# A change to a kernel

A Trainium2 kernel in raw Bass. Each change is traced through the code before it is run; then its result is given, and at the end why.

## The inputs

The reference program's inputs, by name, type and shape:

~~~text
x: float32 [16, 112, 512]
ctx_2048: float32 [16, 375, 512]
mask_BxSxS2_ff0: float32 [16, 112, 375]
L0_xattn_Wq: float32 [512, 512]
L0_xattn_bq: float32 [512]
L0_xattn_Wk: float32 [512, 512]
L0_xattn_bk: float32 [512]
L0_xattn_Wv: float32 [512, 512]
L0_xattn_bv: float32 [512]
L0_ffn_w_up_q: int32 [2048, 512]
L0_ffn_w_up_scale: float32 [2048, 8]
L0_ffn_b_up: float32 [2048]
L0_ffn_w_up_lora_a: float32 [512, 16]
L0_ffn_w_up_lora_b: float32 [16, 2048]
L0_ffn_w_down_q: int32 [512, 2048]
L0_ffn_w_down_scale: float32 [512, 32]
L0_ffn_b_down: float32 [512]
L0_ffn_w_down_lora_a: float32 [2048, 16]
L0_ffn_w_down_lora_b: float32 [16, 512]
~~~

## The kernel

This version passes the check below. Parts that the changes do not touch are left out, as marked.

~~~python
from contextlib import ExitStack
import concourse.bass as bass
from concourse import mybir
ALU = mybir.AluOpType
ACT = mybir.ActivationFunctionType
F32 = mybir.dt.float32
F32R = mybir.dt.float32r
I32 = mybir.dt.int32
P = 128
B, S, E = 16, 112, 512
CTX = 263
KEYS = S + CTX
KPAD = KEYS + 1
VROWS = 3 * P - S
H, R = 2048, 16
KT_E = E // P
GB = 4
GS = GB * S
GROUPS = B // GB
HT = H // P
CHUNK = 512
TILES = B * S // P
CT = CHUNK // P
FULL = TILES // CT
REST = TILES - FULL * CT
EPS = 1e-5
SCALE = float(E) ** -0.5
ZERO_POINT = 7.5
EARLY = 2
PASSES = ((0, 0), (0, 1), (1, 0))
def build(nc, x, mask, ctx_k, ctx_v, w_qkv, b_qk, b_v, up_q, up_s, b_up, down_q, down_s, b_down,
          lora, y_mid, y_mid_rows, out):
    with ExitStack() as ctx:
        base = nc.sbuf_base
        class Map:
            def __init__(self, at):
                self.at = at
            def sb(self, name, shape, dt):
                size = 4
                for n in shape[1:]:
                    size *= n
                t = nc.alloc_sbuf_tensor_at(name, shape, dt, offset=self.at)
                self.at += (size + 31) // 32 * 32
                return t
        base = (base + 31) // 32 * 32
        m = Map(base)
        ident = m.sb("ident", [P, P], F32)
# ... lines 48 to 70 left out
        xT = [m.sb(f"xT{h}", [P, KT_E, GS], F32R) for h in range(2)]
# ... lines 72 to 76 left out
        wv_split = [m.sb(f"wv_split{h}", [P, KT_E, E], F32R) for h in range(2)]
# ... lines 78 to 91 left out
        m = Map(phase_at)
        q_int = m.sb("q_int", [P, 2, 2, E], I32)
        w_real = m.sb("w_real", [P, 2, 2, E], F32)
        up_w = [[m.sb(f"up_w{n}_{h}", [P, KT_E, P], F32R) for h in range(2)] for n in range(EARLY)]
        down_w = [[m.sb(f"down_w{n}_{h}", [P, E], F32R) for h in range(2)] for n in range(EARLY)]
        assert m.at <= rows_at
        m = Map(rows_at)
# ... lines 99 to 101 left out
        assert m.at <= rest_at - 4 * GB * E
        y_in = Map(rest_at - 4 * GB * E).sb("y_in", [P, CT, E], F32)
        m = Map(rest_at)
        hid_high.append(m.sb("hid_high1", [P, CHUNK], F32R))
        hid_low = [m.sb(f"hid_low{n}", [P, CHUNK], F32R) for n in range(2)]
        hidT = [hid_high, hid_low]
        for n in range(EARLY, HT):
            up_w.append([m.sb(f"up_w{n}_{h}", [P, KT_E, P], F32R) for h in range(2)])
            down_w.append([m.sb(f"down_w{n}_{h}", [P, E], F32R) for h in range(2)])
        assert m.at <= nc.sbuf_usable_end, m.at
        ps = ctx.enter_context(nc.psum_tensor("ps", [P, 8, 512], F32))
        QK, LN_T, V_NEW, SCORES, P_T, AV = 0, 2, 3, 4, 5, 6
        LORA_UP, LORA_DOWN, HID, ACC = 0, 1, 3, (5, 6, 7, 2)
        Z_FIRST, Z_LATER = (7, 2), (0, 1)
        def sem(name):
            return ctx.enter_context(nc.semaphore(name))
        s_x = [sem(f"s_x{n}") for n in range(GB)]
        s_xres = [sem(f"s_xres{n}") for n in range(2)]
        s_kctx = [sem(f"s_kctx{n}") for n in range(GB)]
        s_vctx = [sem(f"s_vctx{n}") for n in range(2)]
        s_mask = [sem(f"s_mask{n}") for n in range(2)]
        s_wk = [sem(f"s_wk{n}") for n in range(KT_E)]
        s_w = {n: sem(f"s_w{n}") for n in (0, 2)}
# ... lines 125 to 128 left out
        s_res = [sem(f"s_res{n}") for n in range(CT)]
        s_q = [sem(f"s_q{n}") for n in range(2)]
        s_out = [sem(f"s_out{n}") for n in range(CT)]
        xt_t = sem("xt_t")
        kproj = sem("kproj")
        qproj = sem("qproj")
        vproj = sem("vproj")
        scored = sem("scored")
        p_t = sem("p_t")
        av_done = sem("av_done")
        z_t = sem("z_t")
        lora_up_done = sem("lora_up_done")
        lora_down_done = sem("lora_down_done")
        up_done = sem("up_done")
        down_done = sem("down_done")
# ... lines 144 to 157 left out
        hid_real = sem("hid_real")
        hid_hi = sem("hid_hi")
        wk_lo = sem("wk_lo")
        w_lo = sem("w_lo")
        lora_lo = sem("lora_lo")
        bq_ready = sem("bq_ready")
# ... lines 164 to 168 left out
        k_lo = sem("k_lo")
        v_evac = sem("v_evac")
        v_lo = sem("v_lo")
        maxed = sem("maxed")
        soft = sem("soft")
        inv = sem("inv")
        p_lo = sem("p_lo")
        y_done = sem("y_done")
        z_lo = sem("z_lo")
        up_step = sem("up_step")
        down_step = sem("down_step")
        up_real = sem("up_real")
        down_real = sem("down_real")
        up_lo = sem("up_lo")
        down_lo = sem("down_lo")
        hid_lo = sem("hid_lo")
        out_done = sem("out_done")
        const_step = sem("const_step")
        const_ready = sem("const_ready")
        pads = sem("pads")
        lora_zero = sem("lora_zero")
        root = sem("root")
        res_ready = sem("res_ready")
        block = ctx.enter_context(nc.Block())
        LAST = GROUPS - 1
        def groups(eng, body):
            body(0, True, False)
            with eng.Fori(1, LAST) as g:
                body(g, False, False)
            body(LAST, False, True)
        def chunks(eng, body):
            body(0, CT, CT, True)
            with eng.Fori(1, FULL - 1) as c:
                body(c, CT, CT, False)
            body(FULL - 1, CT, REST, False)
            body(FULL, REST, 0, False)
        UP_A, UP_B, DOWN_A, DOWN_B = 0, E, E + H, E + 2 * H
        @block.sync
        def _(sp):
            def load_x(b, slot):
                sp.dma_start(x_in[0:S, slot, :], x[b]).then_inc(s_x[slot], 16)
            def load_mask(b, slot):
                sp.dma_start(mask_sb[0:S, slot, 0:KEYS], mask[b]).then_inc(s_mask[slot], 16)
            def load_k(b, i):
                sp.dma_start(k_raw[:, i, :, S:KEYS], ctx_k[b]).then_inc(s_kctx[i], 16)
            def load_v(b, slot):
                sp.dma_start(v_raw[S:P, slot, 0, :], ctx_v[b, 0:P - S, :]).then_inc(s_vctx[slot], 16)
                sp.dma_start(v_raw[:, slot, 1:3, :],
                             ctx_v[b, P - S:VROWS, :].rearrange("(t p) e -> p t e", p=P)).then_inc(s_vctx[slot], 16)
            def load_res(b, slot):
                sp.dma_start(x_res[0:S, slot, :], x[b]).then_inc(s_xres[slot], 16)
# ... lines 220 to 245 left out
            def group(g, first, last):
# ... lines 247 to 256 left out
                for i in range(GB):
# ... lines 258 to 268 left out
                    if not (first and i == 0) and not (last and i > 0):
                        sp.wait_ge(k_lo, b)
                        load_k(b + GB - 1, (i - 1) % GB)
                    if last and i < EARLY:
                        if i == 0:
                            sp.wait_ge(qproj, GROUPS * KT_E)
                        load_w(i)
            def load_y(t, slot):
                sp.dma_start(y_in[:, slot, :], y_mid_rows[bass.ts(t, P), :]).then_inc(s_y[slot], 16)
            def load_w(n):
                k = n % 2
                sp.dma_start(q_int[:, k, 0, :], up_q[n]).then_inc(s_q[k], 16)
                sp.dma_start(q_int[:, k, 1, :], down_q[n]).then_inc(s_q[k], 16)
                for half in range(2):
                    rows = slice(half * (P // 2), (half + 1) * (P // 2))
                    sp.dma_start(w_real[rows, k, 0, :], up_s[half, n].partition_broadcast(P // 2)).then_inc(s_q[k], 16)
                    sp.dma_start(w_real[rows, k, 1, :], down_s[half, n].partition_broadcast(P // 2)).then_inc(s_q[k], 16)
            groups(sp, group)
            def next_rows(c, following):
                for j in range(following):
                    sp.wait_ge(z_t, c * CT + j + 1)
                    load_y(c * CT + CT + j, j)
            for n in range(EARLY, HT):
                if n == 4:
                    for k in range(2):
                        sp.wait_ge(s_ymid[k], 16 * (B // 2))
                    next_rows(0, CT)
                sp.wait_ge(up_lo, n - 1)
                sp.wait_ge(down_lo, n - 1)
                load_w(n)
            def chunk(c, tiles, following, first):
                if first:
                    sp.wait_ge(lora_up_done, HT)
                    sp.wait_ge(lora_down_done, HT)
                else:
                    next_rows(c, following)
                for j in range(tiles):
                    if not first:
                        sp.wait_ge(s_out[j], 16 * c)
                    sp.dma_start(y_res[:, j, :], y_mid_rows[bass.ts(c * CT + j, P), :]).then_inc(s_res[j], 16)
# ... lines 309 to 312 left out
        def _(pool):
            pool.memset(ident[:], 0.0).then_inc(const_step, 1)
            pool.memset(minus_half[:], -0.5).then_inc(const_step, 1)
            pool.wait_ge(const_step, 2)
            pool.affine_select(out=ident[:], in_=ident[:], compare_op=ALU.not_equal, fill=1.0, base=0,
                               pattern=[[-1, P]], channel_multiplier=1).then_inc(const_ready, 1)
            pool.memset(lora_raw[:], 0.0).then_inc(lora_zero, 1)
            pool.memset(k_raw[:, :, :, KEYS:KPAD], 0.0).then_inc(pads, 1)
            pool.memset(probs[:, :, KEYS:3 * P], 0.0).then_inc(pads, 1)
            def inv_root(n, slot, rows):
                pool.wait_ge(stats, n + 1)
                pool.tensor_tensor(rstd[0:rows, slot, :], var_eps[0:rows, slot, :], minus_half[0:rows, :],
                                   ALU.pow).then_inc(root, 1)
            for b in range(GB):
                inv_root(b, b % 2, S)
            def store_mid(b, slot):
                pool.wait_ge(y_done, b + 1)
                pool.dma_start(y_mid[b], y_out[0:S, slot, :]).then_inc(s_ymid[slot], 16)
            def group(g, first, last):
                if not first:
                    store_mid(g * GB - 2, 0)
                for i in range(GB):
                    if i == 2 and not first:
                        store_mid(g * GB - 1, 1)
                    inv_root(g * GB + GB + i, i % 2, P if last else S)
                for i in range(GB - 2):
                    store_mid(g * GB + i, i % 2)
            groups(pool, group)
            store_mid(B - 2, 0)
            store_mid(B - 1, 1)
            def chunk(c, tiles, following, first):
                for j in range(following):
                    inv_root(c * CT + (B + CT + j), j % 2, P)
                for j in range(tiles):
                    pool.wait_ge(s_res[j], 16 * c + 16)
                    pool.tensor_tensor(y_res[:, j, :], y_res[:, j, :], bdown_row[:], ALU.add).then_inc(res_ready, 1)
                for j in range(tiles):
                    pool.wait_ge(out_done, c * CT + j + 1)
                    pool.dma_start(out[bass.ts(c * CT + j, P), :], y_res[:, j, :]).then_inc(s_out[j], 16)
            chunks(pool, chunk)
        @block.scalar
        def _(act):
            def w_high(which):
                act.wait_ge(s_w[which], 16)
                high = wv_split[0][:] if which == 2 else qk_split[0][:, which, :, :]
                act.activation(high.rearrange("p k f -> p (k f)"), w_stage[:, which, :],
                               ACT.Copy, scale=SCALE if which == 0 else 1.0).then_inc(w_hi, 1)
            def xt_evacuate(b, i):
                act.wait_ge(xt_t, b + 1)
                act.activation(xT_next[:, :, i * S:(i + 1) * S],
                               ps[:, LN_T, 0:KT_E * S].rearrange("p (k s) -> p k s", k=KT_E),
                               ACT.Copy).then_inc(xt_evac, 1)
            def v_high(b, half_b, slot):
                act.wait_ge(v_evac, b + 1)
                act.wait_ge(s_vctx[slot], half_b * 32 + 32)
                act.wait_ge(av_done, b)
                act.activation(v_split[0][:], v_raw[:, slot, :, :], ACT.Copy).then_inc(v_hi, 1)
            def v_high_first():
                act.wait_ge(v_evac, 1)
                act.wait_ge(s_vctx[0], 32)
                act.activation(v_split[0][:], v_raw[:, 0, :, :], ACT.Copy).then_inc(v_hi, 1)
            def p_high(b, first):
                act.wait_ge(p_t, b + 1)
                if not first:
                    act.wait_ge(av_done, b)
                act.activation(pT[0][:].rearrange("p t s -> p (t s)"), ps[:, P_T, 0:3 * S],
                               ACT.Copy).then_inc(p_hi, 1)
            def k_high(g, i, first):
                b = g * GB + i
                act.wait_ge(k_evac, g * KT_E + KT_E)
                act.wait_ge(s_kctx[i], 16 * g + 16)
                if first and i == 0:
                    act.wait_ge(pads, 2)
                else:
                    act.wait_ge(scored, b)
                act.activation(kT[0][:], k_raw[:, i, :, :], ACT.Copy).then_inc(k_hi, 1)
# ... lines 389 to 393 left out
            def group(g, first, last):
                for k in range(KT_E):
                    if first and k == 0:
                        act.wait_ge(xt_evac, GB)
                    elif k == 0:
                        act.wait_ge(xt_evac, g * GB + GB)
                        act.wait_ge(vproj, g * GB)
                    act.activation(xT[0][:, k, :], xT_next[:, k, :], ACT.Copy).then_inc(xt_hi, 1)
                if not first:
                    v_high(g * GB - 1, g * 2 - 1, 1)
                    p_high(g * GB - 1, False)
                for f in range(KT_E):
                    if first and f < 2:
                        w_high(2 * f)
                    elif first:
                        if f == 2:
                            act.wait_ge(s_lora_in, 64)
                            act.wait_ge(wk_lo, KT_E)
                            act.wait_ge(w_lo, 2)
                        cols = slice((f - 2) * (E + H), (f - 1) * (E + H))
                        act.activation(lora_w[:, cols], lora_raw[:, cols], ACT.Copy).then_inc(lora_hi, 1)
# ... lines 415 to 425 left out
                for f in range(KT_E):
                    act.wait_ge(qproj, g * KT_E + f + 1)
                    act.activation(qT[0][:, f, :], ps[:, QK + f % 2, 0:GS], ACT.Identity,
                                   bias=bq_scaled[:, f:f + 1]).then_inc(q_hi, 1)
                    if not last:
# ... lines 431 to 433 left out
                for i in range(GB):
                    b = g * GB + i
                    if i == 1 and first:
                        v_high_first()
                        p_high(0, True)
                    elif i > 0:
                        v_high(b - 1, g * 2 + (i - 1) // 2, (i - 1) % 2)
                        p_high(b - 1, False)
                    if i < GB - 1:
                        k_high(g, i + 1, first)
# ... lines 444 to 447 left out
                    act.activation(probs[0:S, i % 2, 0:KEYS], logits[0:S, i % 2, 0:KEYS], ACT.Exp,
                                   bias=minus_max[0:S, i % 2, :],
                                   accum_out=row_sum[0:S, i % 2, :]).then_inc(exp_done, 1)
                    if last and 1 <= i <= EARLY:
                        up_high(i - 1)
                        down_high(i - 1)
            def z_high(t, j, banks):
                act.wait_ge(z_t, t + 1)
                act.activation(zT[0][:, :, j * P:(j + 1) * P],
                               ps[:, banks[j % 2], :].rearrange("p (k s) -> p k s", k=KT_E),
                               ACT.Copy).then_inc(z_hi, 1)
            def hidden(c, n, width, first):
                act.wait_ge(up_done, c * HT + n + 1)
                if not (first and n == 0):
                    act.wait_ge(hid_lo, c * HT + n)
                act.activation(hid_raw[:, 0:width], ps[:, HID + n % 2, 0:width], ACT.Relu,
                               bias=bup_col[:, n:n + 1]).then_inc(hid_real, 1)
                if not (first and n < 2):
                    act.wait_ge(down_done, c * HT + n - 1)
                act.activation(hidT[0][n % 2][:, 0:width], ps[:, HID + n % 2, 0:width], ACT.Relu,
                               bias=bup_col[:, n:n + 1]).then_inc(hid_hi, 1)
            def up_high(n):
                act.wait_ge(up_real, n + 1)
                act.activation(up_w[n][0][:].rearrange("p k h -> p (k h)"), w_real[:, n % 2, 0, :],
                               ACT.Copy).then_inc(up_hi, 1)
            def down_high(n):
                act.wait_ge(down_real, n + 1)
                act.activation(down_w[n][0][:], w_real[:, n % 2, 1, :], ACT.Copy).then_inc(down_hi, 1)
            groups(act, group)
            for j in range(2):
                z_high(j, j, Z_FIRST)
            p_high(B - 1, False)
            for j in range(2, CT):
                z_high(j, j, Z_FIRST)
            v_high(B - 1, B // 2 - 1, 1)
            def chunk(c, tiles, following, first):
                for n in range(HT):
                    if first and n + EARLY < HT:
                        if n == 1:
                            act.wait_ge(y_done, B)
                            for k in range(2):
                                act.wait_ge(s_ymid[k], 16 * (B // 2))
                        up_high(n + EARLY)
                    hidden(c, n, tiles * P, first)
                    if first and n + EARLY < HT:
                        down_high(n + EARLY)
                for j in range(following):
                    if j == 0:
                        act.wait_ge(up_done, c * HT + HT)
                    z_high(c * CT + CT + j, j, Z_LATER)
            chunks(act, chunk)
        @block.vector
        def _(dve):
            def ln_stats(n, src, slot, rows):
                dve.bn_stats(bn_raw[0:rows, slot, :], src).then_inc(stats_step, 1)
                dve.wait_ge(stats_step, 2 * n + 1)
                dve.memset(gate[:], 0.0)
                dve.bn_aggr(mean_var[0:rows, slot, :], bn_raw[0:rows, slot, :]).then_inc(stats_step, 1)
                dve.wait_ge(stats_step, 2 * n + 2)
                dve.tensor_scalar(var_eps[0:rows, slot, :], mean_var[0:rows, slot, 1:2], EPS, None,
                                  ALU.add).then_inc(stats, 1)
            def ln_apply(n, dst, src, slot, rows):
                dve.wait_ge(root, n + 1)
                dve.tensor_scalar(dst, src, mean_var[0:rows, slot, 0:1], rstd[0:rows, slot, :],
                                  ALU.subtract, ALU.mult).then_inc(norm, 1)
            def x_stats(g, i):
                dve.wait_ge(s_x[i], g * 16 + 16)
                ln_stats(g * GB + i, x_in[0:S, i, :], i % 2, S)
            def x_apply(b, i, fresh):
                if not fresh:
                    dve.wait_ge(xt_t, b - 1)
                ln_apply(b, x_norm[0:S, i % 2, :], x_in[0:S, i, :], i % 2, S)
            def w_low(which, n):
                dve.wait_ge(w_hi, n + 1)
                hi, lo = ((wv_split[h][:] if which == 2 else qk_split[h][:, which, :, :]).rearrange("p k f -> p (k f)")
                          for h in range(2))
                hi = hi.bitcast(F32)
                dve.scalar_tensor_tensor(lo, w_stage[:, which, :], SCALE if which == 0 else 1.0, hi,
                                         ALU.mult, ALU.subtract).then_inc(w_lo, 1)
            for b in range(0, GB, 2):
                x_stats(0, b)
# ... lines 529 to 531 left out
            for k in range(KT_E):
                dve.wait_ge(wk_hi, k + 1)
                dve.tensor_tensor(qk_split[1][:, 1, k, :], w_stage[:, 1, k * E:(k + 1) * E],
                                  qk_split[0][:, 1, k, :].bitcast(F32), ALU.subtract).then_inc(wk_lo, 1)
            def v_evacuate(b, slot, fresh):
                dve.wait_ge(vproj, b + 1)
                if not fresh:
                    dve.wait_ge(v_lo, b - 1)
                dve.tensor_tensor(v_raw[0:S, slot, 0, :], ps[0:S, V_NEW, :], bv_row[0:S, :],
                                  ALU.add).then_inc(v_evac, 1)
            def v_low(b, slot):
                dve.wait_ge(v_hi, b + 1)
                dve.tensor_tensor(v_split[1][:], v_raw[:, slot, :, :], v_split[0][:].bitcast(F32),
                                  ALU.subtract).then_inc(v_lo, 1)
            def p_low(b):
                dve.wait_ge(p_hi, b + 1)
                dve.tensor_tensor(pT[1][:].rearrange("p t s -> p (t s)"), ps[:, P_T, 0:3 * S],
                                  pT[0][:].rearrange("p t s -> p (t s)").bitcast(F32),
                                  ALU.subtract).then_inc(p_lo, 1)
            def k_low(b, i):
                dve.wait_ge(k_hi, b + 1)
                dve.tensor_tensor(kT[1][:], k_raw[:, i, :, :], kT[0][:].bitcast(F32),
                                  ALU.subtract).then_inc(k_lo, 1)
            def softmax_shift(b, half_b, slot, fresh):
                dve.wait_ge(scored, b + 1)
                dve.wait_ge(s_mask[slot], half_b * 16 + 16)
                if not fresh:
                    dve.wait_ge(exp_done, b - 1)
                dve.memset(gate[:], 0.0)
                dve.tensor_tensor_reduce(logits[0:S, slot, 0:KEYS], ps[0:S, SCORES, 0:KEYS],
                                         mask_sb[0:S, slot, 0:KEYS], 1.0, -3.0e38, ALU.add, ALU.max,
                                         row_max[0:S, slot, :]).then_inc(maxed, 1)
                dve.wait_ge(maxed, b + 1)
                dve.tensor_scalar(minus_max[0:S, slot, :], row_max[0:S, slot, :], -1.0, None,
                                  ALU.mult).then_inc(soft, 1)
            def attended(b, half_b, slot, fresh):
                dve.wait_ge(exp_done, b + 1)
                dve.reciprocal(inv_sum[0:S, slot, :], row_sum[0:S, slot, :]).then_inc(inv, 1)
                dve.wait_ge(inv, b + 1)
                dve.wait_ge(av_done, b + 1)
                dve.wait_ge(s_xres[slot], half_b * 16 + 16)
                if not fresh:
                    dve.wait_ge(s_ymid[slot], half_b * 16)
                dve.scalar_tensor_tensor(y_out[0:S, slot, :], ps[0:S, AV, :], inv_sum[0:S, slot, :],
                                         x_res[0:S, slot, :], ALU.mult, ALU.add).then_inc(y_done, 1)
            def lora_low(half):
                dve.wait_ge(lora_hi, half + 1)
                a, b, na, nb = ((UP_A, UP_B, E, H), (DOWN_A, DOWN_B, H, E))[half]
                for at, rows, n in ((a, slice(64, 128), na), (b, slice(32, 64), nb), (b, slice(96, 128), nb)):
                    part = lora_w[rows, at:at + n]
                    low = dve.tensor_tensor(part, lora_raw[rows, at:at + n], part.bitcast(F32), ALU.subtract)
                low.then_inc(lora_lo, 1)
            def rows_stats(g, i, last):
                if last:
                    y_stats(i, 16, i % 2, i)
                else:
                    x_stats(g + 1, i)
            def rows_apply(g, i, last):
                if last:
                    y_apply(i, i % 2, i)
                else:
                    x_apply(g * GB + GB + i, i, False)
            def group(g, first, last):
                for k in range(KT_E):
                    dve.wait_ge(xt_hi, g * KT_E + k + 1)
                    dve.tensor_tensor(xT[1][:, k, :], xT_next[:, k, :], xT[0][:, k, :].bitcast(F32),
                                      ALU.subtract).then_inc(xt_lo, 1)
                if first:
                    w_low(0, 0)
                    w_low(2, 1)
                    dve.wait_ge(s_bias, 64)
                    dve.tensor_scalar(bq_scaled[:], bqk_col[:, 0:KT_E], SCALE, None, ALU.mult).then_inc(bq_ready, 1)
                else:
                    attended(g * GB - 2, g * 2 - 1, 0, False)
                    v_low(g * GB - 1, 1)
                    p_low(g * GB - 1)
# ... lines 608 to 611 left out
                if first:
                    lora_low(0)
                else:
                    attended(g * GB - 1, g * 2 - 1, 1, False)
                k_low(g * GB, 0)
                rows_stats(g, 2, last)
                rows_stats(g, 3, last)
                for f in range(KT_E):
                    dve.wait_ge(q_hi, g * KT_E + f + 1)
                    dve.scalar_tensor_tensor(qT[1][:, f, :], ps[:, QK + f % 2, 0:GS], bq_scaled[:, f:f + 1],
                                             qT[0][:, f, :].bitcast(F32), ALU.add, ALU.subtract).then_inc(q_lo, 1)
                    if f < 2:
                        rows_apply(g, 2 + f, last)
                if first:
                    lora_low(1)
                for i in range(GB):
                    b = g * GB + i
                    if i > 0:
                        v_low(b - 1, (i - 1) % 2)
                        p_low(b - 1)
                    softmax_shift(b, g * 2 + i // 2, i % 2, first and i < 2)
                    if i < GB - 1:
                        k_low(b + 1, i + 1)
                    v_evacuate(b, i % 2, first and i < 2)
                    if 0 < i < GB - 1:
                        attended(b - 1, g * 2, i - 1, first)
                    if last and 1 <= i <= EARLY:
                        prepare(i - 1)
            def y_stats(t, c16, slot, j):
                dve.wait_ge(s_y[j], c16)
                ln_stats(t + B, y_in[:, j, :], slot, P)
            def y_apply(t, slot, j):
                ln_apply(t + B, y_in[:, j, :], y_in[:, j, :], slot, P)
            def z_low(t, j, banks):
                dve.wait_ge(z_hi, t + 1)
                dve.tensor_tensor(zT[1][:, :, j * P:(j + 1) * P],
                                  ps[:, banks[j % 2], :].rearrange("p (k s) -> p k s", k=KT_E),
                                  zT[0][:, :, j * P:(j + 1) * P].bitcast(F32), ALU.subtract).then_inc(z_lo, 1)
            def prepare(n):
                k = n % 2
                dve.wait_ge(s_q[k], 96 * (n // 2) + 96)
                for part, bank, step, real, product in ((0, LORA_UP, up_step, up_real, lora_up_done),
                                                        (1, LORA_DOWN, down_step, down_real, lora_down_done)):
                    w = w_real[:, k, part, :]
                    dve.scalar_tensor_tensor(w, q_int[:, k, part, :], -ZERO_POINT, w,
                                             ALU.add, ALU.mult).then_inc(step, 1)
                    dve.wait_ge(step, n + 1)
                    dve.wait_ge(product, n + 1)
                    dve.tensor_tensor(w, ps[:, bank, :], w, ALU.add).then_inc(real, 1)
                dve.wait_ge(up_hi, n + 1)
                dve.tensor_tensor(up_w[n][1][:].rearrange("p k h -> p (k h)"), w_real[:, k, 0, :],
                                  up_w[n][0][:].rearrange("p k h -> p (k h)").bitcast(F32),
                                  ALU.subtract).then_inc(up_lo, 1)
                dve.wait_ge(down_hi, n + 1)
                dve.tensor_tensor(down_w[n][1][:], w_real[:, k, 1, :], down_w[n][0][:].bitcast(F32),
                                  ALU.subtract).then_inc(down_lo, 1)
            groups(dve, group)
            for j in range(2):
                z_low(j, j, Z_FIRST)
            attended(B - 2, B // 2 - 1, 0, False)
            p_low(B - 1)
            for j in range(2, CT):
                z_low(j, j, Z_FIRST)
            v_low(B - 1, 1)
            def chunk(c, tiles, following, first):
                for n in range(HT):
                    if first and n + EARLY < HT:
                        prepare(n + EARLY)
                    if first and n == 0:
                        attended(B - 1, B // 2 - 1, 1, False)
                    if n % 2 == 0 and n >= HT // 2 and (n - HT // 2) // 2 < following:
                        j = (n - HT // 2) // 2
                        y_stats(c * CT + (CT + j), 16 * c + 32, j % 2, j)
                    dve.wait_ge(hid_hi, c * HT + n + 1)
                    if not (first and n < 2):
                        dve.wait_ge(down_done, c * HT + n - 1)
                    dve.tensor_tensor(hidT[1][n % 2][:, 0:tiles * P], hid_raw[:, 0:tiles * P],
                                      hidT[0][n % 2][:, 0:tiles * P].bitcast(F32), ALU.subtract).then_inc(hid_lo, 1)
                    if n % 2 == 0 and n >= HT // 2 and (n - HT // 2) // 2 < following:
                        j = (n - HT // 2) // 2
                        y_apply(c * CT + (CT + j), j % 2, j)
                for j in range(following):
                    z_low(c * CT + (CT + j), j, Z_LATER)
                for j in range(tiles):
                    dve.wait_ge(down_done, c * HT + HT)
                    dve.wait_ge(res_ready, c * CT + j + 1)
                    dve.tensor_tensor(y_res[:, j, :], ps[:, ACC[j], :], y_res[:, j, :], ALU.add).then_inc(out_done, 1)
            chunks(dve, chunk)
        @block.tensor
        def _(pe):
            def product(dst, lhs, rhs, steps, done=None):
                n = len(PASSES) * steps
                for s in range(steps):
                    for a, b in PASSES:
                        i = s * len(PASSES) + PASSES.index((a, b))
                        last = pe.matmul(dst, lhs(a, s), rhs(b, s), start=(i == 0), stop=(i == n - 1))
                if done is not None:
                    last.then_inc(done, 1)
            def x_transpose(b, slot, fresh):
                pe.wait_ge(norm, b + 1)
                if not fresh:
                    pe.wait_ge(xt_evac, b)
                for k in range(KT_E):
                    last = pe.transpose(ps[:, LN_T, k * S:(k + 1) * S], x_norm[0:S, slot, k * P:(k + 1) * P],
                                        ident[0:S, 0:S])
                last.then_inc(xt_t, 1)
            def p_transpose(b, slot, fresh):
                pe.wait_ge(exp_done, b + 1)
                if fresh:
                    pe.wait_ge(pads, 2)
                else:
                    pe.wait_ge(p_lo, b)
                for t in range(3):
                    last = pe.transpose(ps[:, P_T, t * S:(t + 1) * S], probs[0:S, slot, t * P:(t + 1) * P],
                                        ident[0:S, 0:S])
                last.then_inc(p_t, 1)
            def attend(b, fresh):
                pe.wait_ge(p_lo, b + 1)
                pe.wait_ge(v_lo, b + 1)
                if not fresh:
                    pe.wait_ge(y_done, b)
                product(ps[0:S, AV, :], lambda h, t: pT[h][:, t, :], lambda h, t: v_split[h][:, t, :], 3, av_done)
            pe.wait_ge(const_ready, 1)
            for b in range(GB):
                x_transpose(b, b % 2, b == 0)
            def group(g, first, last):
                for which, done in ((1, kproj), (0, qproj)):
                    if first and which == 0:
                        pe.wait_ge(w_lo, 1)
                    for f in range(KT_E):
                        if which == 1 and f < 2 and not first:
                            pe.wait_ge(q_lo, g * KT_E - 1 + f)
# ... lines 744 to 749 left out
                        for k in range(KT_E):
# ... lines 751 to 754 left out
                            for a, b in PASSES:
                                mm = pe.matmul(ps[:, QK + f % 2, 0:GS],
                                               qk_split[a][:, which, k, f * P:(f + 1) * P], xT[b][:, k, :],
                                               start=(k == 0 and (a, b) == PASSES[0]),
                                               stop=(k == KT_E - 1 and (a, b) == PASSES[-1]))
                        mm.then_inc(done, 1)
                        if which == 0 and not last:
                            x_transpose(g * GB + GB + f, f % 2, False)
                    if which == 1 and not first:
                        attend(g * GB - 1, False)
                for i in range(GB):
                    b = g * GB + i
                    pe.wait_ge(k_lo, b + 1)
                    pe.wait_ge(q_lo, g * KT_E + KT_E)
                    if not (first and i == 0):
                        pe.wait_ge(maxed, b)
                    product(ps[0:S, SCORES, 0:KPAD], lambda h, k: qT[h][:, k, i * S:(i + 1) * S],
                            lambda h, k: kT[h][:, k, :], KT_E, scored)
                    if first and i == 0:
                        pe.wait_ge(w_lo, 2)
                    else:
                        pe.wait_ge(v_evac, b)
                    product(ps[0:S, V_NEW, :], lambda h, k: xT[h][:, k, i * S:(i + 1) * S],
                            lambda h, k: wv_split[h][:, k, :], KT_E, vproj)
                    if last and i == GB - 1:
                        for j in range(2):
                            z_transpose(j, j, True, Z_FIRST)
                    if i > 0:
                        attend(b - 1, first and i == 1)
                    p_transpose(b, i % 2, first and i == 0)
                    if last and 1 <= i <= EARLY:
                        lora_products(i - 1)
            def z_transpose(t, j, fresh, banks):
                pe.wait_ge(norm, t + B + 1)
                if not fresh:
                    pe.wait_ge(z_lo, t - 1)
                for k in range(KT_E):
                    last = pe.transpose(ps[:, banks[j % 2], k * P:(k + 1) * P], y_in[:, j, k * P:(k + 1) * P], ident[:])
                last.then_inc(z_t, 1)
            def lora_products(n):
                pe.wait_ge(q_lo, GROUPS * KT_E)
                if n > 0:
                    pe.wait_ge(up_real, n)
                for k in range(KT_E):
                    last = pe.matmul(ps[:, LORA_UP, k * P:(k + 1) * P], lora_w[:, UP_A + k * P:UP_A + (k + 1) * P],
                                     lora_w[:, UP_B + n * P:UP_B + (n + 1) * P], start=True, stop=True)
                last.then_inc(lora_up_done, 1)
                if n > 0:
                    pe.wait_ge(down_real, n)
                pe.matmul(ps[:, LORA_DOWN, :], lora_w[:, DOWN_A + n * P:DOWN_A + (n + 1) * P],
                          lora_w[:, DOWN_B:DOWN_B + E], start=True, stop=True).then_inc(lora_down_done, 1)
            def up(c, n, width, first):
                if first:
                    pe.wait_ge(up_lo, n + 1)
                if not (first and n < 2):
                    pe.wait_ge(hid_hi, c * HT + n - 1)
                product(ps[:, HID + n % 2, 0:width], lambda h, k: up_w[n][h][:, k, :],
                        lambda h, k: zT[h][:, k, 0:width], KT_E, up_done)
            def down(c, n, tiles, first):
                if first:
                    pe.wait_ge(down_lo, n + 1)
                pe.wait_ge(hid_lo, c * HT + n + 1)
                for j in range(tiles):
                    if n == 0 and not first:
                        pe.wait_ge(out_done, (c - 1) * CT + j + 1)
                    for a, b in PASSES:
                        mm = pe.matmul(ps[:, ACC[j], :], hidT[a][n % 2][:, j * P:(j + 1) * P], down_w[n][b][:],
                                       start=(n == 0 and (a, b) == PASSES[0]),
                                       stop=(n == HT - 1 and (a, b) == PASSES[-1]))
                mm.then_inc(down_done, 1)
            groups(pe, group)
            for j in range(2, CT):
                z_transpose(j, j, False, Z_FIRST)
            def chunk(c, tiles, following, first):
                for n in range(HT):
                    if first and n + EARLY < HT:
                        lora_products(n + EARLY)
                    if n == 0:
                        pe.wait_ge(z_lo, c * CT + tiles)
                    if first and n == 0:
                        pe.wait_ge(v_evac, B)
                    if first and n == 1:
                        pe.wait_ge(maxed, B)
                    up(c, n, tiles * P, first)
                    if first and n == 0:
                        attend(B - 1, False)
                    if first and n == 1:
                        pe.wait_ge(y_done, B)
                    if n > 0:
                        down(c, n - 1, tiles, first)
                if first:
                    pe.wait_ge(up_real, HT)
                    pe.wait_ge(down_real, HT)
                for j in range(min(2, following)):
                    z_transpose(c * CT + (CT + j), j, False, Z_LATER)
                down(c, HT - 1, tiles, first)
                for j in range(2, following):
                    z_transpose(c * CT + (CT + j), j, False, Z_LATER)
            chunks(pe, chunk)
def kernel(x, ctx_2048, mask_BxSxS2_ff0, L0_xattn_Wq, L0_xattn_bq, L0_xattn_Wk, L0_xattn_bk, L0_xattn_Wv,
           L0_xattn_bv, L0_ffn_w_up_q, L0_ffn_w_up_scale, L0_ffn_b_up, L0_ffn_w_up_lora_a, L0_ffn_w_up_lora_b,
           L0_ffn_w_down_q, L0_ffn_w_down_scale, L0_ffn_b_down, L0_ffn_w_down_lora_a, L0_ffn_w_down_lora_b):
    import concourse.bacc as bacc
    import numpy as np
    from concourse.bass_utils import run_bass_kernel_spmd
    x, ctx, mask = (np.asarray(a) for a in (x, ctx_2048, mask_BxSxS2_ff0))
    tail = ctx[:, :CTX]
    mask = np.concatenate([mask[:, :, CTX:], mask[:, :, :CTX]], axis=2)
    ctx_k = tail.reshape(B, CTX, KT_E, P).transpose(0, 3, 2, 1)
    ctx_v = np.zeros((B, VROWS, E), ctx.dtype)
    ctx_v[:, :CTX] = tail
    w_qkv = np.stack([np.asarray(w).reshape(E, KT_E, P).transpose(2, 1, 0).reshape(P, KT_E * E)
                      for w in (L0_xattn_Wq, L0_xattn_Wk, L0_xattn_Wv)])
    b_qk = np.concatenate([np.asarray(b).reshape(KT_E, P).T for b in (L0_xattn_bq, L0_xattn_bk)], axis=1)
    per = P // 64
    up_q = np.asarray(L0_ffn_w_up_q).reshape(HT, P, KT_E, P).transpose(0, 3, 2, 1).reshape(HT, P, E)
    up_s = np.asarray(L0_ffn_w_up_scale).reshape(HT, P, KT_E, per).transpose(3, 0, 2, 1).reshape(per, HT, E)
    down_q = np.asarray(L0_ffn_w_down_q).reshape(E, HT, P).transpose(1, 2, 0)
    down_s = np.asarray(L0_ffn_w_down_scale).reshape(E, HT, per).transpose(2, 1, 0)
    lora = np.concatenate([np.asarray(L0_ffn_w_up_lora_a).T, np.asarray(L0_ffn_w_up_lora_b),
                           np.asarray(L0_ffn_w_down_lora_a).T, np.asarray(L0_ffn_w_down_lora_b)], axis=1)
    arrays = {
        "x": x, "mask": mask, "ctx_k": ctx_k, "ctx_v": ctx_v, "w_qkv": w_qkv, "b_qk": b_qk,
        "b_v": np.asarray(L0_xattn_bv), "up_q": up_q, "up_s": up_s,
        "b_up": np.asarray(L0_ffn_b_up).reshape(HT, P).T, "down_q": down_q, "down_s": down_s,
        "b_down": np.asarray(L0_ffn_b_down), "lora": lora,
    }
    arrays = {f"in_{name}": np.ascontiguousarray(a) for name, a in arrays.items()}
    nc = bacc.Bacc("TRN2", target_bir_lowering=False, num_devices=1)
    args = {name[3:]: nc.dram_tensor(name, a.shape, mybir.dt.from_np(a.dtype), kind="ExternalInput").ap()
            for name, a in arrays.items()}
    y_mid = nc.dram_tensor("y_mid", (B, S, E), F32, kind="Internal").ap()
    out = nc.dram_tensor("out_0", (B * S, E), F32, kind="ExternalOutput").ap()
    build(nc, y_mid=y_mid, y_mid_rows=y_mid.rearrange("b s e -> (b s) e"), out=out, **args)
    result = run_bass_kernel_spmd(nc, [arrays], core_ids=[0])
    return result.results[0]["out_0"].reshape(B, S, E)
~~~

## The check

Each version is built for the chip and then run in the instruction-level simulator with its race detector on. The run must end, and the outputs must be finite and agree with the reference within bounds. A version can fail by a data race, a semaphore race, a deadlock, NaN or inf, wrong values, a read of memory that it has not written, or a refusal by the build. The simulator fills memory that was never written with NaN and refuses most reads of bytes that still belong to an earlier tile.

## Change 1, to the kernel above

~~~diff
--- before.py
+++ after.py
@@ -112,7 +112,7 @@
         ps = ctx.enter_context(nc.psum_tensor("ps", [P, 8, 512], F32))
         QK, LN_T, V_NEW, SCORES, P_T, AV = 0, 2, 3, 4, 5, 6
         LORA_UP, LORA_DOWN, HID, ACC = 0, 1, 3, (5, 6, 7, 2)
-        Z_FIRST, Z_LATER = (7, 2), (0, 1)
+        Z_FIRST, Z_LATER = (7, 2, 7, 2), (0, 1, HID, 1)
         def sem(name):
             return ctx.enter_context(nc.semaphore(name))
         s_x = [sem(f"s_x{n}") for n in range(GB)]
@@ -175,8 +175,6 @@
         p_lo = sem("p_lo")
         y_done = sem("y_done")
         z_lo = sem("z_lo")
-        up_step = sem("up_step")
-        down_step = sem("down_step")
         up_real = sem("up_real")
         down_real = sem("down_real")
         up_lo = sem("up_lo")
@@ -187,6 +185,8 @@
         const_ready = sem("const_ready")
         pads = sem("pads")
         lora_zero = sem("lora_zero")
+        centred = sem("centred")
+        scaled = sem("scaled")
         root = sem("root")
         res_ready = sem("res_ready")
         block = ctx.enter_context(nc.Block())
@@ -289,7 +289,7 @@
                     sp.wait_ge(z_t, c * CT + j + 1)
                     load_y(c * CT + CT + j, j)
             for n in range(EARLY, HT):
-                if n == 4:
+                if n == 6:
                     for k in range(2):
                         sp.wait_ge(s_ymid[k], 16 * (B // 2))
                     next_rows(0, CT)
@@ -319,6 +319,13 @@
             pool.memset(lora_raw[:], 0.0).then_inc(lora_zero, 1)
             pool.memset(k_raw[:, :, :, KEYS:KPAD], 0.0).then_inc(pads, 1)
             pool.memset(probs[:, :, KEYS:3 * P], 0.0).then_inc(pads, 1)
+            def dequantise(n):
+                k = n % 2
+                pool.wait_ge(s_q[k], 96 * (n // 2) + 96)
+                codes = q_int[:, k, :, :].bitcast(F32)
+                pool.tensor_scalar(codes, q_int[:, k, :, :], -ZERO_POINT, None, ALU.add).then_inc(centred, 1)
+                pool.wait_ge(centred, n + 1)
+                pool.tensor_tensor(w_real[:, k, :, :], codes, w_real[:, k, :, :], ALU.mult).then_inc(scaled, 1)
             def inv_root(n, slot, rows):
                 pool.wait_ge(stats, n + 1)
                 pool.tensor_tensor(rstd[0:rows, slot, :], var_eps[0:rows, slot, :], minus_half[0:rows, :],
@@ -335,13 +342,22 @@
                     if i == 2 and not first:
                         store_mid(g * GB - 1, 1)
                     inv_root(g * GB + GB + i, i % 2, P if last else S)
-                for i in range(GB - 2):
-                    store_mid(g * GB + i, i % 2)
+                if last:
+                    dequantise(0)
+                store_mid(g * GB, 0)
+                if last:
+                    dequantise(1)
+                store_mid(g * GB + 1, 1)
             groups(pool, group)
             store_mid(B - 2, 0)
+            dequantise(EARLY)
             store_mid(B - 1, 1)
             def chunk(c, tiles, following, first):
+                ready = EARLY + 1
                 for j in range(following):
+                    while first and ready < min(HT, HT // 2 + 2 * j + EARLY + 2):
+                        dequantise(ready)
+                        ready += 1
                     inv_root(c * CT + (B + CT + j), j % 2, P)
                 for j in range(tiles):
                     pool.wait_ge(s_res[j], 16 * c + 16)
@@ -454,7 +470,7 @@
             def z_high(t, j, banks):
                 act.wait_ge(z_t, t + 1)
                 act.activation(zT[0][:, :, j * P:(j + 1) * P],
-                               ps[:, banks[j % 2], :].rearrange("p (k s) -> p k s", k=KT_E),
+                               ps[:, banks[j], :].rearrange("p (k s) -> p k s", k=KT_E),
                                ACT.Copy).then_inc(z_hi, 1)
             def hidden(c, n, width, first):
                 act.wait_ge(up_done, c * HT + n + 1)
@@ -624,6 +640,7 @@
                         rows_apply(g, 2 + f, last)
                 if first:
                     lora_low(1)
+                v_evacuate(g * GB, 0, first)
                 for i in range(GB):
                     b = g * GB + i
                     if i > 0:
@@ -632,11 +649,13 @@
                     softmax_shift(b, g * 2 + i // 2, i % 2, first and i < 2)
                     if i < GB - 1:
                         k_low(b + 1, i + 1)
-                    v_evacuate(b, i % 2, first and i < 2)
+                        v_evacuate(b + 1, (i + 1) % 2, first and i == 0)
                     if 0 < i < GB - 1:
                         attended(b - 1, g * 2, i - 1, first)
+                    if last and i > 1:
+                        weights_low(i - 2)
                     if last and 1 <= i <= EARLY:
-                        prepare(i - 1)
+                        add_products(i - 1)
             def y_stats(t, c16, slot, j):
                 dve.wait_ge(s_y[j], c16)
                 ln_stats(t + B, y_in[:, j, :], slot, P)
@@ -645,19 +664,18 @@
             def z_low(t, j, banks):
                 dve.wait_ge(z_hi, t + 1)
                 dve.tensor_tensor(zT[1][:, :, j * P:(j + 1) * P],
-                                  ps[:, banks[j % 2], :].rearrange("p (k s) -> p k s", k=KT_E),
+                                  ps[:, banks[j], :].rearrange("p (k s) -> p k s", k=KT_E),
                                   zT[0][:, :, j * P:(j + 1) * P].bitcast(F32), ALU.subtract).then_inc(z_lo, 1)
-            def prepare(n):
+            def add_products(n):
                 k = n % 2
-                dve.wait_ge(s_q[k], 96 * (n // 2) + 96)
-                for part, bank, step, real, product in ((0, LORA_UP, up_step, up_real, lora_up_done),
-                                                        (1, LORA_DOWN, down_step, down_real, lora_down_done)):
-                    w = w_real[:, k, part, :]
-                    dve.scalar_tensor_tensor(w, q_int[:, k, part, :], -ZERO_POINT, w,
-                                             ALU.add, ALU.mult).then_inc(step, 1)
-                    dve.wait_ge(step, n + 1)
+                for part, bank, real, product in ((0, LORA_UP, up_real, lora_up_done),
+                                                  (1, LORA_DOWN, down_real, lora_down_done)):
+                    dve.wait_ge(scaled, n + 1)
                     dve.wait_ge(product, n + 1)
-                    dve.tensor_tensor(w, ps[:, bank, :], w, ALU.add).then_inc(real, 1)
+                    dve.tensor_tensor(w_real[:, k, part, :], ps[:, bank, :], w_real[:, k, part, :],
+                                      ALU.add).then_inc(real, 1)
+            def weights_low(n):
+                k = n % 2
                 dve.wait_ge(up_hi, n + 1)
                 dve.tensor_tensor(up_w[n][1][:].rearrange("p k h -> p (k h)"), w_real[:, k, 0, :],
                                   up_w[n][0][:].rearrange("p k h -> p (k h)").bitcast(F32),
@@ -676,7 +694,8 @@
             def chunk(c, tiles, following, first):
                 for n in range(HT):
                     if first and n + EARLY < HT:
-                        prepare(n + EARLY)
+                        add_products(n + EARLY)
+                        weights_low(n + EARLY)
                     if first and n == 0:
                         attended(B - 1, B // 2 - 1, 1, False)
                     if n % 2 == 0 and n >= HT // 2 and (n - HT // 2) // 2 < following:
@@ -731,6 +750,13 @@
                 if not fresh:
                     pe.wait_ge(y_done, b)
                 product(ps[0:S, AV, :], lambda h, t: pT[h][:, t, :], lambda h, t: v_split[h][:, t, :], 3, av_done)
+            def v_new(g, i, first):
+                if first and i == 0:
+                    pe.wait_ge(w_lo, 2)
+                else:
+                    pe.wait_ge(v_evac, g * GB + i)
+                product(ps[0:S, V_NEW, :], lambda h, k: xT[h][:, k, i * S:(i + 1) * S],
+                        lambda h, k: wv_split[h][:, k, :], KT_E, vproj)
             pe.wait_ge(const_ready, 1)
             for b in range(GB):
                 x_transpose(b, b % 2, b == 0)
@@ -762,6 +788,7 @@
                             x_transpose(g * GB + GB + f, f % 2, False)
                     if which == 1 and not first:
                         attend(g * GB - 1, False)
+                v_new(g, 0, first)
                 for i in range(GB):
                     b = g * GB + i
                     pe.wait_ge(k_lo, b + 1)
@@ -770,12 +797,8 @@
                         pe.wait_ge(maxed, b)
                     product(ps[0:S, SCORES, 0:KPAD], lambda h, k: qT[h][:, k, i * S:(i + 1) * S],
                             lambda h, k: kT[h][:, k, :], KT_E, scored)
-                    if first and i == 0:
-                        pe.wait_ge(w_lo, 2)
-                    else:
-                        pe.wait_ge(v_evac, b)
-                    product(ps[0:S, V_NEW, :], lambda h, k: xT[h][:, k, i * S:(i + 1) * S],
-                            lambda h, k: wv_split[h][:, k, :], KT_E, vproj)
+                    if i < GB - 1:
+                        v_new(g, i + 1, first)
                     if last and i == GB - 1:
                         for j in range(2):
                             z_transpose(j, j, True, Z_FIRST)
@@ -789,7 +812,7 @@
                 if not fresh:
                     pe.wait_ge(z_lo, t - 1)
                 for k in range(KT_E):
-                    last = pe.transpose(ps[:, banks[j % 2], k * P:(k + 1) * P], y_in[:, j, k * P:(k + 1) * P], ident[:])
+                    last = pe.transpose(ps[:, banks[j], k * P:(k + 1) * P], y_in[:, j, k * P:(k + 1) * P], ident[:])
                 last.then_inc(z_t, 1)
             def lora_products(n):
                 pe.wait_ge(q_lo, GROUPS * KT_E)
@@ -835,21 +858,25 @@
                         pe.wait_ge(v_evac, B)
                     if first and n == 1:
                         pe.wait_ge(maxed, B)
+                    if n == HT - 1:
+                        if first:
+                            pe.wait_ge(up_real, HT)
+                            pe.wait_ge(down_real, HT)
+                        for j in range(min(2, following)):
+                            z_transpose(c * CT + (CT + j), j, False, Z_LATER)
                     up(c, n, tiles * P, first)
+                    if n == HT - 1 and following > 2:
+                        pe.wait_ge(hid_hi, c * HT + HT - 1)
+                        z_transpose(c * CT + (CT + 2), 2, True, Z_LATER)
                     if first and n == 0:
                         attend(B - 1, False)
                     if first and n == 1:
                         pe.wait_ge(y_done, B)
                     if n > 0:
                         down(c, n - 1, tiles, first)
-                if first:
-                    pe.wait_ge(up_real, HT)
-                    pe.wait_ge(down_real, HT)
-                for j in range(min(2, following)):
-                    z_transpose(c * CT + (CT + j), j, False, Z_LATER)
+                if following > 3:
+                    z_transpose(c * CT + (CT + 3), 3, False, Z_LATER)
                 down(c, HT - 1, tiles, first)
-                for j in range(2, following):
-                    z_transpose(c * CT + (CT + j), j, False, Z_LATER)
             chunks(pe, chunk)
 def kernel(x, ctx_2048, mask_BxSxS2_ff0, L0_xattn_Wq, L0_xattn_bq, L0_xattn_Wk, L0_xattn_bk, L0_xattn_Wv,
            L0_xattn_bv, L0_ffn_w_up_q, L0_ffn_w_up_scale, L0_ffn_b_up, L0_ffn_w_up_lora_a, L0_ffn_w_up_lora_b,
~~~

### Trace

1. Hunks in order. (a) `Z_FIRST, Z_LATER` become four-entry tuples; Z_LATER uses banks 0, 1, 3, 1. (b) `up_step`, `down_step` go; `centred`, `scaled` come. (c) SP reloads y_in at n == 6 instead of 4. (d) Pool gains `dequantise` on q_int and w_real. (e) Pool calls it between the stores of the last group, after `store_mid(B - 2, 0)`, and among the `inv_root` calls of chunk 0. (f) z_high, z_low and z_transpose index `banks[j]`. (g) `v_evacuate` runs one batch ahead. (h) `prepare` splits into `add_products` and `weights_low`; in the last group the latter runs one trip later. (i) PE `v_new` runs one batch ahead. (j) PE z_transposes move to n == 15; j = 2 goes to bank HID, j = 3 before the last `down`.

2. Constants: B=16, GB=4, GROUPS=4, HT=16, TILES=14, FULL=3, REST=2. Chunks have (tiles, following) = (4,4), (4,4), (4,2), (2,0). Z_FIRST gives the same banks as `j % 2` did. The printed uses of the removed semaphores were all in `prepare`, and the semaphore count stays equal.

3. V_NEW, bank 3. PE `v_new(g, i)` waits `v_evac >= g*GB + i`, the old threshold for the same batch, so the bank is read out before it is overwritten. Group 0: `v_new(0,0)` waits `w_lo` 2, and DVE did both `w_low` calls earlier. DVE `v_evacuate(0)` waits vproj 1. In trip 0 PE does scores(0), then v_new(1) waiting v_evac 1. DVE does softmax_shift(0), k_low(1), v_evacuate(1) waiting vproj 2. No cycle appears.

4. Can the earlier evacuation overwrite v_raw while it is in use? Batch b+1 shares slot (i+1)%2 with b-1. `dve.wait_ge(v_lo, b - 1)` with argument b+1 asks v_lo >= b, so v_low(b-1) is finished; that call stands at the top of the same trip, or for trip 0 at the group's head. Batches 0 and 1 are fresh. For b = g*GB the wait is b-1, and v_low(b-1) ran at the group's head. The DMA writes other rows (S:P) or columns 1:3.

5. xT and wv_split: ACT refills xT[0] only after `vproj, g * GB`, which counts all of the previous group's v_new calls; xT[1] follows through xt_hi. Last trip of a group: `i < GB - 1` stops at batch g*GB+3, so the count is unchanged. Closed.

6. Legality of `dequantise`. With `codes = q_int[...].bitcast(F32)` as its output, `pool.tensor_scalar` is an in-place elementwise conversion from int32 to fp32 in SBUF; sizes match. The Trainium skill warns that consecutive Pool instructions do not order the Q7 cores; here `centred` is waited anyway and partitions stay the same. No PSUM operand is involved. The value (q - 7.5)*scale equals the old one.

7. Who writes the bytes first? load_w makes 2 + 4 DMAs, 96 counts; the wait is 96*(n//2)+96, a full count. Reload n waits up_lo and down_lo >= n-1, hence weights_low(n-2) is done, which follows up_real, which follows `scaled`. So Pool's read of s_q, q_int and w_real is ordered before the next DMA writes and increments. DVE waits `scaled >= n+1` before reading w_real.

8. Last group, deadlock question. Pool: inv_roots, dequantise(0), store_mid(12), dequantise(1), store_mid(13). SP issues load_w(0) after qproj 16. DVE trip 1: attended(12) gives y_done 13, then add_products(0) waits scaled 1 and lora_up_done 1. PE trip 1 issues lora_products(0) after p_transpose(13), which needs exp_done 14 from ACT, before ACT's up_high(0). DVE trip 2: attended(13), weights_low(0), add_products(1). weights_low(0) needs up_hi and down_hi, given in ACT's trip 1 from up_real 1 and down_real 1. Trip 3: weights_low(1), from ACT trip 2. SP's waits before load_w(1) are partly left out: group; nothing printed makes them depend on store_mid(13). Both weights_low calls for EARLY = 2 occur.

9. Does dequantise(2) before `store_mid(B - 1, 1)` hang? It needs s_q[0] 192, from load_w(2), which waits up_lo and down_lo 1: supplied in step 8. store_mid(14) before it needs y_done 15: attended(14) comes after z_low(1), before chunk 0. DVE chunk 0, n=0: add_products(2), weights_low(2), attended(15); then Pool stores 15. ACT's n == 1 wait on s_ymid is thereby met.

10. Pool in chunk 0. j=0: limit min(16, 12), so dequantise 3 to 11, then inv_root. dequantise(11) needs load_w(11), hence up_lo 10, weights_low(9) at DVE n=7. y_stats(0) is at n=8, after that. j=1: 12 and 13; 13 needs weights_low(11) at n=9, and y_stats(1) is at n=10. j=2: 14 and 15; 15 needs weights_low(13) at n=11, before n=12. j=3 adds none. DVE's add_products(12) at n=10 needs dequantise(12), preceded on Pool only by inv_root j=0, whose stats came at n=8. `scaled` reaches 16.

11. SP at n=6: next_rows needs z_t 4 and s_ymid 128 on each slot; PE transposes tiles 2 and 3 before its chunk, and the stores precede Pool's dequantise(3). Loads finish before DVE n=8 needs `s_y >= 32`; load_w(6) comes behind them, needed for add_products(6) at n=4. Question: can DVE at n=4 wait for something SP holds? SP's s_ymid wait depends on attended(15) at n=0 only, so it is released in time.

12. PE at n=15, chunk 0. `up_real`, `down_real` 16 come from DVE n=13, so banks 0 and 1 are free of LoRA. z_transpose j=0,1 wait norm from y_apply at n=8 and 10, and z_lo 3 and 4, already met by the chunk-start wait `c * CT + tiles`. In chunk 1 bank 1's last reader is z_low(7), and j=1 waits z_lo 8. zT is not overwritten early: z_high first waits `up_done, c * HT + HT`, placed after up(15).

13. Bank 3 for j=2: hidden(14) was its last reader. `pe.wait_ge(hid_hi, c * HT + HT - 1)` counts 15, covering n=14, whose raw read precedes it on ACT's FIFO. DVE's hidden subtraction reads hid_raw, not PSUM. up(15) is in bank 4. Norm for j=2 comes at DVE n=12. Afterwards up(c+1, 0) writes bank 3 only after `z_lo, c * CT + tiles`, counting z_low of j=2.

14. j=3 in bank 1 waits z_lo >= c*CT+6, i.e. z_low(j=1). To reach it DVE finishes n=15, needing hid_hi 16 and down_done 14; down(13) ran at PE n=14. ACT hidden(15) needs hid_lo 15 and down_done 14, also met. z_high(0), z_high(1) then run on banks 0 and 1. Its norm came at DVE n=14. down(15) follows, and only later do DVE's output adds wait on it. Chunk 2 has following 2, so j=2 and 3 vanish; chunk 3 has none.

15. Nothing followed ends in a fault. The riskiest access is the transpose into HID's bank with `fresh` True; the hid_hi wait before it and the z_lo wait at the next chunk's head close it. A residual risk lies in SP's unseen group waits and Pool's in-place conversion. The forecast is a pass.

Verdict before the run: it passes the check (chance of passing: 84 in 100).

### Result

The version passed the check.

## Why change 1 passed

A near version deadlocked:

~~~text
DeadlockException: Deadlock detected!
simulate(): machine quiescent with 29 timeline(s) still parked — deadlock:
  core 0 I-1312: parked on SemWait { wait: SyncWait { sync_type: semaphore, id: 184, ant_name: Some("up_real"), wait_mode: sem_ge_imm, wait_value: Some(12), wait_reg: None }, receive_overhead_ns: 8 }
  core 0 I-2366: parked on SemWait { wait: SyncWait { sync_type: semaphore, id: 196, ant_name: Some("root"), wait_mode: sem_ge_imm, wait_value: Some(21), wait_reg: None }, receive_overhead_ns: 7 }
[cut]
~~~

From that version to this one:

~~~diff
--- before.py
+++ after.py
@@ -354,8 +354,9 @@
             store_mid(B - 1, 1)
             def chunk(c, tiles, following, first):
-                if first:
-                    for n in range(EARLY + 1, HT):
-                        dequantise(n)
+                ready = EARLY + 1
                 for j in range(following):
+                    while first and ready < min(HT, HT // 2 + 2 * j + EARLY + 2):
+                        dequantise(ready)
+                        ready += 1
                     inv_root(c * CT + (B + CT + j), j % 2, P)
                 for j in range(tiles):
~~~

The place that could most easily have broken is Pool's order in chunk 0: dequantise competes there with `inv_root`. In the near version Pool ran `for n in range(EARLY + 1, HT)` before the first `inv_root`. `dequantise(13)` needs `load_w(13)`, which SP holds until `up_lo` and `down_lo` reach 12, so `weights_low(11)` at DVE trip 9. DVE cannot get there: at the end of trip 8 `y_apply` waits `root` for row 16 + 4 = 20, that is 21, which is Pool's `inv_root` behind the loop. The message prints exactly `root` 21. The `up_real` 12 wait would be met by `add_products(11)` at trip 9; it is likely ACT's `up_high(11)` or PE's `lora_products(12)`, since the message names no engine.

`while first and ready < min(HT, HT // 2 + 2 * j + EARLY + 2)` stops at `dequantise(11 + 2j)` before `inv_root` j. Its load needs `weights_low(9 + 2j)`, done at trip 7 + 2j, while `y_apply` j stands in trip 8 + 2j. The bound is not too low either: trip 8 + 2j needs `dequantise(10 + 2j)`. The rule, that each queue takes its waits in program order, is read from the code and agrees with the message.

On a chip. No chip run of this version is shown, and a pass in the simulator leaves that open.

The trace in hindsight. The forecast was right. Step 10 decided it: it counted `dequantise` 3 to 11, 12 and 13, 14 and 15 against the loads and against `y_stats` at trips 8, 10 and 12, and the recount agrees. Step 15 ranked the transpose into bank 3 as riskiest; that access is sound by `hid_hi`, but the near version broke at the Pool order of step 10. Step 8 rested partly on left-out SP lines in `group`; the pass settles that doubt for the simulator, as it does the in-place `codes` conversion of step 6.

To carry over. When work moves to a queue that also serves another engine, count for each item which trip of that engine must have finished first, and check that no item placed ahead of a result needs a trip that is itself waiting for that result.
